# A change to a kernel

A Trainium2 kernel in raw Bass. Each change is traced through the code before it is run; then its result is given, and at the end why.

## The inputs

From the reference program:

~~~python
kernel_name = 'mk_vit_tower_d2_tok_img256_r4_281842'
~~~

The reference program's inputs, by name, type and shape:

~~~text
x: float32 [16, 64, 128, 64]
L0_tok_W: float32 [64, 1152]
L0_attn_qkv_w: float32 [192, 64]
L0_attn_qkv_b: float32 [192]
L0_attn_proj_w: float32 [64, 64]
L0_attn_proj_b: float32 [64]
L0_attn_bias_table: float32 [104]
L0_ffn_route_id: int32 [64]
L0_ffn_Wi: float32 [128, 64]
L0_ffn_bi: float32 [128]
L0_ffn_Wr: float32 [2, 16, 128, 128]
L0_ffn_br: float32 [2, 16, 128]
L0_ffn_Ws: float32 [2, 1, 128, 128]
L0_ffn_bs: float32 [2, 1, 128]
L0_ffn_Wo: float32 [64, 128]
L0_ffn_bo: float32 [64]
L1_attn_qkv_w: float32 [192, 64]
L1_attn_proj_w: float32 [64, 64]
L1_attn_proj_b: float32 [64]
L1_ffn_Wg: float32 [64, 8]
L1_ffn_bg: float32 [8]
L1_ffn_W1: float32 [8, 64, 128]
L1_ffn_b1: float32 [8, 128]
L1_ffn_W2: float32 [8, 128, 64]
L1_ffn_b2: float32 [8, 64]
~~~

## The kernel

This version passes the check below. Parts that the changes do not touch are left out, as marked.

~~~python
from contextlib import ExitStack
import concourse.bass as bass
from concourse import mybir
F32 = mybir.dt.float32
BF16 = mybir.dt.bfloat16
I32 = mybir.dt.int32
ALU = mybir.AluOpType
ACT = mybir.ActivationFunctionType
AX = mybir.AxisListType
B, C, T, V_LEN = 16, 64, 128, 64
N_TOK = 1024
P = 128
JT = N_TOK // P
H, HD = 8, 8
HID = 128
E = 8
G = 4
EPS = 1e-5
PARTS = 3
PROD = PARTS * PARTS * HD
WINDOW = 7
K_MAX = 96
K_NAT = 96
K_ALL = K_MAX + PARTS
UNITS = 16
HEAD_GROUPS = [(0, 1, 2, 3, 4, 5, 6, 7)]
ROWS_H = 0
HEADS = 4
SUPER = 32
SUPERS = 4
N_ACC = SUPERS // 2
LEAD = 14
TURN = 5
RING_USES = SUPER + 1
TILES = 8
ATTN = SUPERS * SUPER
DMA_QK = (PARTS + 1) * PARTS * 16
DMA_MAX = HEADS * 16
N_TILES = 2 * B * ATTN
FAR = 2.0 ** 100
SIDE_BANKS = {
    "TOKA": ((1,), (0,)), "TOKB": ((0,),), "TOKC": ((0,),), "TR": ((0,),), "QK": ((0, 1),), "QV": ((0, 1),),
    "CT": ((0,), (1,)), "OTR": ((0,),), "PROJ": ((0, 1),), "H1": ((0, 1),), "L0": ((0,), (1,)),
    "L1": ((0,), (1,)), "WO": ((0,),), "GATE": ((0, 1),), "MT": ((0,),), "OUT": ((0,),), "FY0": ((1,),),
}
class Lin:
    def __init__(self, k, c):
        self.k, self.c = k, c
    def __add__(self, n):
        return Lin(self.k + n.k, self.c + n.c) if isinstance(n, Lin) else Lin(self.k, self.c + n)
    __radd__ = __add__
    def __sub__(self, n):
        return self + (-n)
    def __mul__(self, n):
        return Lin(self.k * n, self.c * n)
    __rmul__ = __mul__
def side_parts(stages):
    for name, b, *more in stages:
        n = max(len(SIDE_BANKS.get(name, ())), 1)
        for k in range(n):
            yield (name, b, k, k == n - 1, *more)
def buffer_of(a, b):
    if isinstance(b, int):
        if (a, b) == (0, 0):
            return 1
        if (a, b) == (1, B - 1):
            return 0
    return a
def loads_before(a, b):
    if isinstance(b, int):
        if (a, b) == (0, 0):
            return 0
        if (a, b) == (1, B - 1):
            return b
    return b - 1 if a == 0 else b + 1
def tiles_before_free(a, b):
    if a == 0:
        return 0 if isinstance(b, int) and b == 0 else (2 * b - 2) * ATTN
    return 2 * b * ATTN if isinstance(b, int) and b == B - 1 else (2 * b + 1) * ATTN
def side_schedule(r, f1, f2, f3, first=False, last=False):
    at = {n: [] for n in range(2 * ATTN)}
    def put(n, name, b, *more, every=2):
        for k, part in enumerate(side_parts([(name, b, *more)])):
            at[n + every * k].append(part)
    def middle_of(b, n):
        for dn, name, *more in ((0, "CT"), (5, "OTR"), (8, "PROJ", 0), (11, "LN1", "a"),
                                (17, "LN2", "a"), (18, "BO"), (25, "TR", "a"), (28, "H1"), (32, "L0"),
                                (38, "L1"), (44, "WO"), (47, "LN1", "1"), (53, "LN2", "1"),
                                (61, "TR", "1"), (64, "QK", 1), (68, "QV", 1)):
            put(n + dn, name, b, *more)
    def short_middle_of(b, n):
        for dn, name, *more in ((0, "CT"), (4, "OTR"), (6, "PROJ", 0), (8, "LN1", "a"),
                                (12, "LN2", "a"), (12, "BO"), (18, "TR", "a"), (20, "H1"), (22, "L0"),
                                (26, "L1"), (30, "WO"), (32, "LN1", "1"), (36, "LN2", "1"),
                                (42, "TR", "1"), (44, "QK", 1), (46, "QV", 1), (54, "SCR", 1),
                                (54, "VC", 1), (58, "RL", 1)):
            put(n + dn, name, b, *more)
    if first:
        put(0, "ZK", 1)
        short_middle_of(r, 4)
        put(72, "HO0", r + 1)
    else:
        put(2, "SCR", r, 1)
        put(3, "VC", r, 1)
        put(16, "RL", r, 1)
    if f2:
        put(4, "LX", r + 2, 0)
    if f1:
        put(4, "CT", r - 1)
        put(10, "OTR", r - 1)
        put(13, "PROJ", r - 1, 1)
        put(16, "LN1", r - 1, "m")
        put(22, "LN2", r - 1, "m")
        put(30, "TR", r - 1, "m")
        put(33, "GATE", r - 1)
        put(40, "RANK", r - 1)
        put(44, "MT", r - 1)
        put(48, "FW", r - 1)
        for k in range(E + 1):
            put(51 + 3 * k, f"FY{k}", r - 1)
        put(82, "OUT", r - 1)
    if f2:
        put(78, "TOKA", r + 2)
        put(83, "LX", r + 2, 1)
        put(97, "TOKB", r + 2)
        put(102, "TOKC", r + 2)
        put(105, "LN1", r + 2, "0")
        put(111, "LN2", r + 2, "0")
        put(119, "TR", r + 2, "0")
        put(122, "QK", r + 2, 0)
        put(126, "QV", r + 2, 0)
        put(131, "VC", r + 2, 0)
        put(135, "SCR", r + 2, 0)
        put(140, "RL", r + 2, 0)
        put(232, "HO0", r + 2)
    if f3:
        put(96, "WCL", r + 1)
        put(120, "WCA", r + 1)
        if last:
            put(130, "ZK", 0)
            short_middle_of(r + 1, 135)
        else:
            middle_of(r + 1, 133)
    put(150, "HO1", r)
    for parts in at.values():
        banks = [bk for x in parts if x[0] in SIDE_BANKS for bk in SIDE_BANKS[x[0]][x[2]]]
        assert len(banks) == len(set(banks)), parts
    return at
def program_phases():
    start = [("TOKA", 0), ("LX", 0, 1), ("TOKB", 0), ("TOKC", 0), ("LN1", 0, "0"),
             ("LN2", 0, "0"), ("TR", 0, "0"), ("QK", 0, 0), ("QV", 0, 0), ("SCR", 0, 0),
             ("VC", 0, 0), ("RL", 0, 0), ("HO0", 0)]
    first = {n: [] for n in range(ATTN)}
    for n, *stages in ((0, ("LX", 1, 0)), (8, ("TOKA", 1), ("LX", 1, 1)), (16, ("TOKB", 1)),
                       (20, ("TOKC", 1)), (24, ("LN1", 1, "0")), (30, ("LN2", 1, "0")),
                       (38, ("TR", 1, "0")), (44, ("QK", 1, 0), ("WCL", 0)), (50, ("QV", 1, 0)),
                       (54, ("SCR", 1, 0), ("VC", 1, 0)), (62, ("RL", 1, 0)), (80, ("WCA", 0))):
        for k, part in enumerate(side_parts(stages)):
            first[n + 2 * k].append(part)
    ending = side_schedule(B - 1, True, False, False)
    last = {n: [] for n in range(ATTN)}
    end = []
    for n in sorted(ending):
        for x in ending[n]:
            if x[0] in ("SCR", "VC", "RL"):
                continue
            if n < ATTN:
                last[n].append(x)
            else:
                end.append(x)
    f1 = side_schedule(B, True, False, False)
    end += [x for n in sorted(f1) for x in f1[n] if x[0] not in ("SCR", "VC", "RL", "HO1")]
    return [
        ("serial", None, 0, list(side_parts(start))),
        ("first", None, 0, first),
        ("pair", 0, ATTN, side_schedule(0, False, True, True, first=True)),
        ("pair", 1, 3 * ATTN, side_schedule(1, True, True, True)),
        *(("pair", r, ATTN + 2 * ATTN * r, side_schedule(r, True, True, True)) for r in range(2, B - 2)),
        ("pair", B - 2, ATTN + 2 * ATTN * (B - 2), side_schedule(B - 2, True, False, True, last=True)),
        ("last", None, ATTN * (2 * B - 1), last),
        ("serial", None, 0, end),
    ]
LOOP_FROM, LOOP_TO = 2, B - 2
def side_counts(side, before):
    found, now = {}, dict(before)
    steps = side if isinstance(side, dict) else {0: side}
    for s in sorted(steps):
        for n, (name, _, k, is_last, *_) in enumerate(steps[s]):
            found[s, n] = dict(now)
            if is_last:
                now[name] = now.get(name, 0) + 1
            if name in SIDE_BANKS:
                for bk in SIDE_BANKS[name][k]:
                    now[f"bank{bk}"] = now.get(f"bank{bk}", 0) + 1
    return found, now
NAMES = ["LX", "TOKA", "TOKB", "TOKC", "LN1", "LN2", "TR", "QK", "QV", "SCR", "VC", "RL", "HO0", "HO1",
         "CT", "OTR", "ZK", "PROJ", "BO", "H1", "L0", "L1", "WO", "GATE", "RANK", "MT", "OUT", "WCL", "WCA",
         "bank0", "bank1", "FW"] + [f"FY{k}" for k in range(E + 1)]
def counted_phases():
# ... lines 200 to 210 left out
    return out
def super_of(kind, it, q):
    n = q // SUPERS
    if kind == "first":
        a, b = 0, n
    elif kind == "last":
        a, b = 1, B - 1 + n
    elif n == 0:
        a, b = 0, it + 1
    elif n == 1:
        a, b = 1, it
    else:
        a, b = (1, B - 1) if isinstance(it, int) and it == B - 2 else (0, it + 2)
    return a, b, q % 2, q % SUPERS // 2
def before_phase(kind, it):
    if kind == "first":
        return None
    if kind == "last":
        return 1, B - 2
    return (0, 0) if isinstance(it, int) and it == 0 else (1, it - 1)
def tower_kernel(nc, x, w_dft, dft, const, onehot, qk_w, v_w, pw, qk_scale, wi, routed, shared, wo, bo,
                 table, route, wg, w1, b2, w2, out):
    with ExitStack() as ctx:
        def sb(name, shape, dt=F32):
            return ctx.enter_context(nc.sbuf_tensor(name, shape, dt))
        def bank(name):
            return ctx.enter_context(nc.psum_tensor(name, [P, 512], F32))
        def sem(name):
            return ctx.enter_context(nc.semaphore(name))
        QA = [sb(f"q_rows{a}", [K_ALL, H, N_TOK], BF16) for a in (0, 1)]
        KA = [sb(f"k_rows{a}", [K_ALL, H, N_TOK], BF16) for a in (0, 1)]
        VZ = [sb(f"v_padded{a}", [P, JT, H, 32]) for a in (0, 1)]
# ... lines 243 to 247 left out
        mrow = sb("max_rows", [PARTS * 4 * HEADS, 2, P], BF16)
# ... lines 249 to 254 left out
        XT = sb("ln_rows", [P, 512])
        Vn = sb("v_natural", [P, JT, 64])
        rec = sb("reciprocals", [P, 2, 4, H])
        OT = sb("attn_or_mask_rows", [P, 512])
        MTf = OT
        WC = sb("group_weights", [P, G, 2, HID + 1])
        WS = sb("shared_weights", [P, 2, HID + 1])
        HE = sb("hidden", [P, E, N_TOK])
        AB, QF = HE[:, 4, :], HE[:, 5, :]
        PT = HE[:, 6:8, :].rearrange("p e n -> p (e n)").bitcast(BF16)[:, 0:PARTS * N_TOK]\
# ... lines 265 to 271 left out
        CT = sb("const", [P, P + 200])
# ... lines 273 to 279 left out
        WQK = [sb(f"w_qk{a}", [P, P]) for a in (0, 1)]
        WV = [sb(f"w_v{a}", [P, 64]) for a in (0, 1)]
        WP = [sb(f"w_proj{a}", [P, 64]) for a in (0, 1)]
# ... lines 283 to 289 left out
        MS = sb("mask_far", [P, E, HID], BF16)
        WI = sb("w_in", [P, HID])
        WO = sb("w_out", [P, 64])
        bob = sb("b_out", [P, 64])
        WG = sb("w_gate", [P, E])
# ... lines 295 to 300 left out
        scr = [nc.dram_tensor(f"q_scratch{a}", (PARTS, 64, N_TOK), BF16, kind="Internal").ap()
               for a in (0, 1)]
        scr_k = [nc.dram_tensor(f"k_scratch{a}", (H, PARTS, HD, N_TOK), BF16, kind="Internal").ap()
                 for a in (0, 1)]
        NAT = [bank("nat0"), bank("nat1"), bank("nat2")]
        ST = [bank("st0"), bank("st1")]
        ACC = bank("acc")
        SIDE = [bank("side0"), bank("side1")]
# ... lines 309 to 311 left out
        nat_ready, nat_free, negm_ready = sem("nat_ready"), sem("nat_free"), sem("negm_ready")
        mchain, parts_ready, keys_clear = sem("mchain"), sem("parts_ready"), sem("keys_clear")
        maxrow_in = [sem("maxrow_in0"), sem("maxrow_in1")]
        st_ready, exp_done, pv_done = sem("st_ready"), sem("exp_done"), sem("pv_done")
# ... lines 316 to 321 left out
        qk_act, split_p, vn_ready, vc_done = sem("qk_act"), sem("split_p"), sem("vn_ready"), sem("vc_done")
        scr_out = sem("scr_out")
        qk_in = [sem("qk_in0"), sem("qk_in1")]
# ... lines 325 to 331 left out
        PHASES = counted_phases()
        block = ctx.enter_context(nc.Block())
        def counter(reg):
            def at(n):
                if isinstance(n, Lin):
                    if n.k:
                        assert n.k * LOOP_FROM + n.c > 0 and n.k > 0, (n.k, n.c)
                        return reg[0] * n.k + n.c
                    n = n.c
                return max(n, 0)
            return at
        def run_phases(eng, reg, body):
            for kind, it, n0, side, found in PHASES:
                if kind == "loop":
                    with eng.Fori(LOOP_FROM, LOOP_TO) as r:
                        reg[0] = r
                        body("pair", it, n0, side, found)
                else:
                    body(kind, it, n0, side, found)
        def over(n, d):
            return Lin(n.k // d, n.c // d) if isinstance(n, Lin) else n // d
        def n_tiles(kind):
            return 2 * ATTN if kind == "pair" else ATTN
        def vc_index(a, b):
            if a == 1:
                return 2 * b + 3 if isinstance(b, Lin) or b < B - 1 else 2 * b + 2
            return 2 * b if isinstance(b, Lin) or b > 0 else 1
        HALVES = (slice(0, 64), slice(64, P))
        ON = sq
        N_SET_DMA = [0]
        SET_DVE, SET_POOL, SET_PE, SET_ACT = 14, 8, 2, 0
        @block.sync
        def _(eng):
            reg = [None]
            at = counter(reg)
            def alone(_):
                eng.sem_inc(sp_passed, 1)
            n_dma = [0]
            def load(dst, src, done=s_dma):
                eng.dma_start(dst, src).then_inc(done, 16)
                n_dma[0] += 16 if done is s_dma else 0
            def load_x(b, half):
                item = x[b if isinstance(b, int) else reg[0] * b.k + b.c]
                for hh in range(2):
                    eng.dma_start(xt[64 * hh:64 * hh + 64, :, :],
                                  item.rearrange("c (m h j) v -> c m h (j v)", h=2, j=4)
                                  [:, 8 * half:8 * half + 8, hh]).then_inc(x_in, 16)
                if half == 0:
                    for hh in range(2):
                        eng.dma_start(xe[64 * hh:64 * hh + 64, :], item[:, T - 1, :]).then_inc(edge_in, 16)
            load(dftc[:, :], dft, s_dft)
            load(w_low, w_dft[:, 0:32].rearrange("f (a o) c -> f a (o c)", a=2), s_dft)
# ... lines 384 to 390 left out
            load(scl[:, :], qk_scale)
            twice = (slice(0, 64), slice(64, P))
            for half in twice:
                load(WI[half, :], wi[0:64])
                load(WG[half, :], wg[0:64])
                load(W1[half, :, :], w1[0:64])
                for a in (0, 1):
                    load(WQK[a][half, :], qk_w[a, 0:64])
                    load(WV[a][half, :], v_w[a, 0:64])
                    for c in range(HEADS):
                        for g in range(2):
                            row, head = half.start + HD * (2 * c + g), HD * (HEADS * g + c)
                            load(WP[a][row:row + HD, :], pw[a, head:head + HD])
            load(WO[:, :], wo)
            load(bob[:, :], bo.unsqueeze(0).to_broadcast([P, 64]))
            load(WS[:, :, :], shared)
            load(W2[:, :, :], w2)
            load(bi[:, :], wi[64].unsqueeze(1))
            load(bg[:, :], wg[64:65].to_broadcast([P, E]))
            for e in range(E):
                load(b1[:, e:e + 1], w1[64, e].unsqueeze(1))
            for a in (0, 1):
                load(bqk[a][:, :], qk_w[a, 64].unsqueeze(1))
                load(bv[a][:, :], v_w[a, 64:65].to_broadcast([P, 64]))
                load(bp[a][:, :], pw[a, 64:65].to_broadcast([P, 64]))
            load(routes[:, :], route.unsqueeze(0))
            N_SET_DMA[0] = n_dma[0]
            eng.wait_ge(s_dve, SET_DVE)
            eng.wait_ge(s_pool, SET_POOL)
            for half in twice:
                load(B2[half.start + E:half.start + 2 * E, :], b2[0:E])
            hot = h0c[0:2 * WINDOW, :, :].rearrange("p j c -> p (j c)").bitcast(BF16)
            for a in (1, 0):
                for s in range(PARTS):
                    row = PROD + WINDOW * s
                    load(QA[a][row:row + WINDOW, :, :],
                         hot[0:WINDOW, :].unsqueeze(1).to_broadcast([WINDOW, H, N_TOK]))
                    load(KA[a][row:row + WINDOW, :, :],
                         PT[0:WINDOW, s, :].unsqueeze(1).to_broadcast([WINDOW, H, N_TOK]))
            N_SET_DMA.append(n_dma[0])
            eng.wait_ge(s_dma, n_dma[0])
            def side_stage(stage, n):
                name, b, _, _, *more = stage
                if name == "LX":
                    half = more[0]
                    alone(eng.wait_ge(x_used, at(2 * b + half)))
                    load_x(b, half)
                elif name == "SCR":
                    u = buffer_of(more[0], b)
                    alone(eng.wait_ge(split_p, at(4 * (n["SCR"] + 1))))
                    alone(eng.wait_ge(qk_in[u], at(DMA_QK * loads_before(more[0], b))))
                    eng.dma_start(scr[u].rearrange("i p n -> p i n"), PT[0:64, :, :]).then_inc(scr_out, 16)
                    for j in range(PARTS):
                        eng.dma_start(scr_k[u][:, j], PT[64:P, j, :]).then_inc(scr_out, 16)
                elif name == "RL":
                    a = more[0]
                    u = buffer_of(a, b)
                    alone(eng.wait_ge(scr_out, at(16 * (1 + PARTS) * (n["RL"] + 1))))
                    alone(eng.wait_ge(st_ready, at(tiles_before_free(a, b))))
                    if a == 1 and isinstance(b, int) and b in (0, B - 1):
                        alone(eng.wait_ge(keys_clear, 1 if b == 0 else 2))
                    for i in range(PARTS):
                        rows = slice(PARTS * HD * i, PARTS * HD * (i + 1))
                        for j in range(PARTS):
                            row = PARTS * HD * i + HD * j
                            eng.dma_start(QA[u][row:row + HD, :, :],
                                          scr[u][i, 0:64, :].rearrange("(h d) n -> d h n", d=HD))\
                                .then_inc(qk_in[u], 16)
                        eng.dma_start(KA[u][rows, :, :],
                                      scr_k[u].rearrange("h j d n -> (j d) h n")).then_inc(qk_in[u], 16)
                elif name == "WCL":
                    alone(eng.wait_ge(hid_ready, at(6 * b)))
                    for g in range(G):
                        idx = b * G + g if isinstance(b, int) else reg[0] * (b.k * G) + (b.c * G + g)
                        e = eng.value_load(routes[0:1, bass.ds(idx, 1)], min_val=0, max_val=15)
                        eng.dma_start(WC[:, g, :, :], routed[bass.ds(e, 1)].squeeze(0)).then_inc(wc_in, 16)
                elif name == "OUT":
                    item = b if isinstance(b, int) else reg[0] * b.k + b.c
                    alone(eng.wait_ge(out_ready, at(b + 1)))
                    eng.dma_start(out[item].rearrange("(p j) d -> p j d", j=JT), ot[:, :, :])\
                        .then_inc(out_dma, 16)
            def body(kind, it, n0, side, found):
                if kind == "serial":
                    for k, stage in enumerate(side):
                        side_stage(stage, found[0, k])
                    return
                for n in range(n_tiles(kind)):
                    for k, stage in enumerate(side[n]):
                        side_stage(stage, found[n, k])
            run_phases(eng, reg, body)
            alone(eng.wait_ge(out_dma, at(16 * B)))
        @block.tensor
        def _(eng):
            reg = [None]
            at = counter(reg)
            eng.wait_ge(s_dft, 48)
            for part, w in enumerate((w_low, HE[0:18, 0:2, :])):
                wv = w.rearrange("f a (o c) -> f a o c", c=64)
                for o in range(32):
                    for c in (0, 64):
                        mm = eng.matmul(SIDE[part][c:c + 64, o * 16:o * 16 + 16], wv[:, o // 16, o % 16, :],
                                        dftc[:, :], start=(o == 0), stop=True, skip_group_check=True)
                mm.then_inc(s_pe, 1)
            eng.wait_ge(s_dma, N_SET_DMA[0])
            for a in range(2):
                mm = eng.matmul(NAT[a][0:WINDOW, :], T3[:, :], prob[0:WINDOW, a, :], start=True, stop=True)
                mm.then_inc(s_pe, 1)
            eng.wait_ge(s_dve, SET_DVE)
            eng.wait_ge(s_pool, SET_POOL)
            eng.wait_ge(s_dma, N_SET_DMA[1])
            def side_bank(n, k, use=0, passed=None):
                eng.wait_ge(side_free[k], at(n[f"bank{k}"] + use))
                if passed is not None:
                    eng.sem_inc(passed, 1)
                return SIDE[k]
            def natural(n, rows, w, cols):
                both = side_bank(n, 0), side_bank(n, 1)
                for j in range(4):
                    for par, half in enumerate(HALVES):
                        mm = eng.matmul(both[par][:, j * cols:j * cols + cols], rows[half, j * P:j * P + P],
                                        w[half, :], start=(j == 0), stop=True, skip_group_check=True)
                        if j == 3:
                            mm.then_inc(side_full[par], 1)
            def tok_block(n, dst, cols, rhs):
                for j in range(4):
                    mm = eng.matmul(dst[:, 0:cols], Wf[:, j, :, :].rearrange("p a o -> p (a o)"), rhs(j),
                                    start=(j == 0), stop=(j == 3))
                return mm
            def side_stage(stage, n, tile, slot):
                name, b, k, is_last, *more = stage
                if name in ("TOKA", "TOKB"):
                    half = name == "TOKB"
                    eng.wait_ge(x_in, at(32 * (2 * b + half + 1)))
                    if name == "TOKA" and k == 0:
                        eng.wait_ge(edge_in, at(32 * (b + 1)))
                        tok_block(n, side_bank(n, 1), 64, lambda j: xe[:, :]).then_inc(side_full[1], 1)
# ... lines 527 to 608 left out
                elif name == "FW":
# ... lines 610 to 612 left out
                    for e in range(E):
                        both = SIDE if e % 2 == 0 else (ST[slot % 2], ST[(slot + 1) % 2])
                        if e == 1:
                            eng.wait_ge(exp_done, at(tile))
                        elif e > 1:
                            eng.wait_ge(he_ready, at(2 * E * b + 2 * (e - 1)))
# ... lines 619 to 637 left out
                elif name == "OUT":
# ... lines 639 to 643 left out
                    mm.then_inc(side_full[0], 1)
            def turn(n0, q, last=False):
                place = 0 if last else TURN
                v = over(n0, SUPER) + q
                eng.wait_ge(parts_ready, at(v))
                eng.wait_ge(nat_free, at(RING_USES * v + place - len(NAT) + 1))
                eng.matmul(NAT[place % len(NAT)][0:PARTS * 4 * HEADS, 0:P],
                           mpart[:, (q - 1) % 2, :, :, :].rearrange("p h i q -> p (h i q)"),
                           ident_b[:, :], start=True, stop=True).then_inc(nat_ready, 1)
            def nat(kind, it, n0, m):
                q, j = m // SUPER, m % SUPER
                a, b, g, half = super_of(kind, it, q)
                u = buffer_of(a, b)
                if q % SUPERS == 0 and j == 0:
                    eng.wait_ge(qk_in[u], at(DMA_QK * (loads_before(a, b) + 1)))
                place = j + (j >= TURN)
                eng.wait_ge(nat_free, at(RING_USES * (over(n0, SUPER) + q) + place - len(NAT) + 1))
                h, c, kh = HEADS * g + j // 8, half * 512 + j % 8 // 2 * P, j % 2
                eng.matmul(NAT[place % len(NAT)][:, :], QA[u][0:K_NAT, h, c:c + P],
                           KA[u][0:K_NAT, h, kh * 512:kh * 512 + 512], start=True, stop=True)\
                    .then_inc(nat_ready, 1)
            def hidden_out(side, found, n, back):
                for name, b, *_ in side.get(n, ()):
                    if name == "FW":
                        eng.wait_ge(he_ready, at(2 * E * (b + 1) - back))
            def scores(kind, it, n0, n, side, found):
                q, i = n // SUPER, n % SUPER
                a, b, g, half = super_of(kind, it, q)
                u = buffer_of(a, b)
                if i == 0:
                    eng.wait_ge(maxrow_in[q % 2], at(DMA_MAX * (over(n0, 2 * SUPER) + q // 2 + 1)))
                eng.wait_ge(exp_done, at(n0 + n - 1))
                hidden_out(side, found, n, 1)
                hidden_out(side, found, n - 1, 0)
                t, h = i // HEADS, HEADS * g + i % HEADS
                eng.matmul(ST[n % 2][:, :], KA[u][0:K_ALL, h, t * P:t * P + P],
                           QA[u][0:K_ALL, h, half * 512:half * 512 + 512], start=True, stop=True)\
                    .then_inc(st_ready, 1)
            def pv(a, b, g, n0, first_tile):
                t = first_tile % SUPER // HEADS
                q = first_tile // SUPER
                if t == 0 and g == 0:
                    eng.wait_ge(acc_free, at(over(n0, 2 * SUPER) + q // 2))
                    if q % SUPERS == 0:
                        eng.wait_ge(vc_done, at(vc_index(a, b)))
                eng.wait_ge(exp_done, at(n0 + first_tile + HEADS))
                for hh in range(HEADS):
                    mm = eng.matmul(ACC[32 * hh:32 * hh + 32, :], VZ[buffer_of(a, b)][:, t, HEADS * g + hh, :],
# ... lines 692 to 694 left out
                mm.then_inc(pv_done, 1)
            def body(kind, it, n0, side, found):
                if kind == "serial":
                    for k, stage in enumerate(side):
# ... lines 699 to 730 left out
        def _(eng):
# ... lines 732 to 736 left out
            def full(n, k, use=0):
                eng.wait_ge(side_full[k], at(n[f"bank{k}"] + use + 1))
                return SIDE[k]
            by_patch = AB[:, :].rearrange("p (j v n) -> p j v n", j=JT, n=2)
            def by_parity(tile, par):
                return tile.rearrange("p (j a q) -> p a j q", j=4, a=2)[:, par]
            def half_patches(bk, half):
                v = bk[:, :].rearrange("p (m v) -> p m v", m=8)
                eng.activation(by_patch[0:64, :, :, half], v[0:64], ACT.Copy)
                if half == 1:
                    eng.activation(by_patch[64:P, JT - 1, :, 0], v[64:P, 0, :], ACT.Copy)
                return eng.activation(by_patch[64:P, 0:JT - 1, :, half], v[64:P, 1:8, :], ACT.Copy)
            def side_stage(stage, n):
                name, b, k, is_last, *more = stage
                if name == "TOKA" and k == 0:
# ... lines 752 to 774 left out
                elif name == "QK":
                    eng.wait_ge(split_p, at(4 * n["QK"]))
                    eng.wait_ge(y_ready, at(n["FY8"]))
                    for par in range(2):
                        bk = full(n, par)
                        eng.activation(by_parity(QF, par), bk[:, :].rearrange("p (j q) -> p j q", j=4),
                                       ACT.Identity, bias=bqk[more[0]][:, 0:1], scale=scl[:, 0:1])\
                            .then_inc(side_free[par], 1)
                elif name == "OTR":
# ... lines 784 to 800 left out
                elif name in ("L0", "L1"):
                    ll = int(name[1])
                    if ll == 0:
                        eng.wait_ge(wc_ready, at(b + 1))
# ... lines 805 to 811 left out
                                             ACT.Relu, bias=WC[:, g, ll, HID:HID + 1])
                    ins.then_inc(side_free[k], 1)
                    eng.wait_ge(side_free[k], at(n[f"bank{k}"] + 1))
                    eng.sem_inc(hid_ready, 1)
                elif name == "MT":
                    eng.wait_ge(hres, at(n["PROJ"]))
                    bk = full(n, 0)
                    eng.activation(MTf[:, :], bk[:, :], ACT.Copy)
                    eng.activation(MTb[:, :], bk[:, :], ACT.Copy).then_inc(side_free[0], 1)
                    eng.wait_ge(side_free[0], at(n["bank0"] + 1))
                    eng.sem_inc(mt_ready, 1)
            def hidden(b, n, slot):
                eng.wait_ge(h1n_ready, at(n["WO"]))
                eng.wait_ge(y_ready, at(b))
                eng.wait_ge(h0n_ready, at(n["TOKC"]))
                eng.wait_ge(scr_out, at(16 * (1 + PARTS) * n["QK"]))
                for e in range(E):
                    both = SIDE if e % 2 == 0 else (ST[slot % 2], ST[(slot + 1) % 2])
                    for par in range(2):
                        eng.wait_ge(fw_ready, at(2 * E * b + 2 * e + par + 1))
                        eng.activation(HE[:, e, par * 512:par * 512 + 512], both[par][:, :], ACT.Gelu,
                                       bias=b1[:, e:e + 1]).then_inc(he_ready, 1)
                eng.wait_ge(he_ready, at(2 * E * (b + 1)))
                eng.sem_inc(xt_used, 1)
            def max_dma(kind, it, n0, q, last=False):
                a, b, g, half = super_of(kind, it, q)
                v0 = over(n0, SUPER)
                turn = RING_USES * (v0 + q + 1) + (0 if last else TURN)
                eng.wait_ge(nat_free, at(turn + 1))
                for hh in range(HEADS):
                    eng.dma_start(QA[buffer_of(a, b)][K_MAX:K_ALL, HEADS * g + hh, half * 512:half * 512 + 512],
                                  mrow[4 * PARTS * hh:4 * PARTS * hh + 4 * PARTS, q % 2, :])\
                        .then_inc(maxrow_in[q % 2], 16)
            def acc_out(half, n0, q):
                if q % SUPERS == 1:
                    eng.wait_ge(tail_d, at(2 * (over(n0, ATTN) + q // SUPERS)))
                eng.wait_ge(pv_done, at(over(n0 + SUPER * (q + 1), HEADS)))
                eng.activation(acc_sb[:, half * 512:half * 512 + 512], ACC[:, :], ACT.Copy)\
                    .then_inc(acc_free, 1)
            def body(kind, it, n0, side, found):
                if kind == "serial":
                    for k, stage in enumerate(side):
                        if stage[0] == "FW":
                            hidden(stage[1], found[0, k], 0)
                        side_stage(stage, found[0, k])
                    return
                if kind == "first":
                    max_dma(kind, it, n0, 0)
                for n in range(n_tiles(kind)):
                    ahead = n + SUPER + LEAD
                    if ahead % SUPER == TURN + 2:
                        q = ahead // SUPER - 1
                        if kind != "last" or q < SUPERS:
                            max_dma(kind, it, n0, q, last=(kind == "last" and q == SUPERS - 1))
                    for k, stage in enumerate(side[n]):
                        if stage[0] == "FW":
                            hidden(stage[1], found[n, k], n)
                    eng.wait_ge(st_ready, at(n0 + n + 1))
                    if n % HEADS == 0:
                        eng.wait_ge(pv_done, at(over(n0 + n - HEADS, HEADS)))
                    eng.activation(prob[:, n % TILES, :], ST[n % 2][:, :], ACT.Exp).then_inc(exp_done, 1)
                    if n % (2 * SUPER) == 2:
                        q = n // SUPER - 1
                        if q >= 0:
                            acc_out(q % SUPERS // 2, n0, q)
                        elif kind != "first":
                            acc_out(1, n0, q)
                    for k, stage in enumerate(side[n]):
                        side_stage(stage, found[n, k])
                if kind == "last":
                    acc_out(1, n0, SUPERS - 1)
            run_phases(eng, reg, body)
        @block.vector
        def _(eng):
            reg = [None]
            at = counter(reg)
            done = [0]
            def step(ins):
                ins.then_inc(s_dve, 1)
                done[0] += 1
                eng.wait_ge(s_dve, done[0])
            for tile in (QA[0], KA[0]):
                ins = eng.memset(tile[64:K_ALL, :, :], 0.0)
            step(ins)
            step(eng.memset(KA[0][K_MAX:K_ALL, :, :], 1.0))
            eng.wait_ge(s_dma, N_SET_DMA[0])
            eng.wait_ge(s_pe, 2)
            for part in range(2):
                for hh in range(2):
                    src = SIDE[part][64 * hh:64 * hh + 64, :].rearrange("c (o a p) -> c a o p", a=2, p=8)
                    for a in range(2):
                        ins = eng.tensor_copy(
                            Wf[64 * hh:64 * hh + 64, :, a, 32 * part:32 * part + 32].rearrange("c j o -> c o j"),
                            src[:, a, :, 4 * hh:4 * hh + 4])
            step(ins)
            eng.tensor_copy(h0c[0:2 * WINDOW, :, :].rearrange("p j c -> p (j c)").bitcast(BF16),
# ... lines 908 to 914 left out
            for half in HALVES:
                for e in range(E):
                    at_e = slice(half.start, half.start + E)
                    ins = eng.tensor_scalar(MS[at_e, e, :],
                                            ident[at_e, half.start + e:half.start + e + 1].to_broadcast([E, HID]),
# ... lines 920 to 937 left out
            def full(n, k, use=0):
                eng.wait_ge(side_full[k], at(n[f"bank{k}"] + use + 1))
                return SIDE[k]
            def nat3(bk):
                return bk[:, :].rearrange("p (j c) -> p j c", j=JT)
            def nat4(bk, cols):
                return bk[:, 0:4 * cols].rearrange("p (j c) -> p j c", j=4)
            def passed_both(n):
                for par in range(2):
                    eng.wait_ge(side_free[par], at(n[f"bank{par}"] + 1))
            def side_stage(stage, n):
                name, b, k, is_last, *more = stage
                if name == "ZK":
                    eng.wait_ge(st_ready, ATTN if b == 1 else ATTN * (2 * B - 2))
                    eng.memset(KA[b][64:K_MAX, :, :], 0.0).then_inc(keys_clear, 1)
                elif name == "TOKC":
                    eng.wait_ge(ho0, at(b))
# ... lines 955 to 995 left out
                elif name == "PROJ":
                    h, turn = (h0c, ho0) if more[0] == 0 else (h1c, ho1)
                    eng.wait_ge(turn, at(b + 1))
                    for par in range(2):
                        bk = full(n, par)
# ... lines 1001 to 1039 left out
                elif name == "OUT":
# ... lines 1041 to 1044 left out
                    eng.sem_inc(out_ready, 1)
            def rows_out(n0, q, last=False):
                place = 0 if last else TURN
                use = RING_USES * (over(n0, SUPER) + q) + place
                eng.wait_ge(maxrow_in[(q - 1) % 2], at(DMA_MAX * (over(n0, 2 * SUPER) + (q - 1) // 2)))
                eng.wait_ge(nat_ready, at(use + 1))
                eng.tensor_copy(mrow[:, (q - 1) % 2, :], NAT[place % len(NAT)][0:PARTS * 4 * HEADS, 0:P])\
                    .then_inc(nat_free, 1)
            def reduce_tile(n0, m):
                q, j = m // SUPER, m % SUPER
                place = j + (j >= TURN)
                eng.wait_ge(nat_ready, at(RING_USES * (over(n0, SUPER) + q) + place + 1))
                if j == 0:
                    eng.wait_ge(negm_ready, at(over(n0, SUPER) + q - 1))
                eng.tensor_reduce(mx[:, q % 2, j // 8, j % 8 // 2, j % 2:j % 2 + 1], NAT[place % len(NAT)][:, :],
                                  AX.X, ALU.max).then_inc(nat_free, 1)
            def super_max(n0, q):
                v = over(n0, SUPER) + q
                eng.wait_ge(nat_free, at(RING_USES * (v + 1)))
                eng.wait_ge(parts_ready, at(v - 1))
                eng.tensor_reduce(neg_max[:, q % 2, :, :], mx[:, q % 2, :, :, :], AX.X, ALU.max, negate=True)\
                    .then_inc(negm_ready, 1)
            def body(kind, it, n0, side, found):
                if kind == "serial":
                    for k, stage in enumerate(side):
# ... lines 1070 to 1091 left out
        def _(eng):
            reg = [None]
            at = counter(reg)
            def alone(_):
                eng.sem_inc(pool_passed, 1)
            n_set = [0]
            def clear(ap, value=0.0):
                eng.memset(ap, value).then_inc(s_pool, 1)
                n_set[0] += 1
                eng.wait_ge(s_pool, n_set[0])
# ... lines 1102 to 1114 left out
            def wide(col):
                return ln_s[:, col, :].unsqueeze(2).to_broadcast([P, JT, 64])
            def side_stage(stage, n):
                name, b, _, is_last, *more = stage
                if not is_last:
# ... lines 1120 to 1141 left out
                elif name == "QK":
                    q = n["QK"]
                    for par in range(2):
                        alone(eng.wait_ge(side_free[par], at(n[f"bank{par}"] + 1)))
                    alone(eng.wait_ge(scr_out, at(16 * (1 + PARTS) * q)))
                    eng.tensor_scalar(PT[:, 0, :], QF[:, :], 1.0, 0.0, ALU.mult, ALU.add).then_inc(split_p, 1)
                    alone(eng.wait_ge(split_p, at(4 * q + 1)))
                    eng.tensor_tensor(QF[:, :], QF[:, :], PT[:, 0, :], ALU.subtract).then_inc(split_p, 1)
                    alone(eng.wait_ge(split_p, at(4 * q + 2)))
                    eng.tensor_scalar(PT[:, 1, :], QF[:, :], 1.0, 0.0, ALU.mult, ALU.add).then_inc(split_p, 1)
                    alone(eng.wait_ge(split_p, at(4 * q + 3)))
                    eng.tensor_tensor(PT[:, 2, :], QF[:, :], PT[:, 1, :], ALU.subtract).then_inc(split_p, 1)
                elif name == "VC":
                    a = more[0]
                    alone(eng.wait_ge(vn_ready, at(n["VC"] + 1)))
                    alone(eng.wait_ge(pv_done, at(over(tiles_before_free(a, b), HEADS))))
                    for g in range(2):
                        heads = slice(HEADS * g, HEADS * g + HEADS)
# ... lines 1160 to 1191 left out
            def split_max(n0, q):
                v = over(n0, SUPER) + q
                alone(eng.wait_ge(negm_ready, at(v + 1)))
                alone(eng.wait_ge(nat_ready, at(RING_USES * (v - 1) + TURN + 1)))
                p, nm, rs = mpart[:, q % 2], neg_max[:, q % 2, :, :], mres[:, q % 2, :, :]
                eng.tensor_scalar(p[:, :, 0, :], nm, 1.0, 0.0, ALU.mult, ALU.add).then_inc(mchain, 1)
                alone(eng.wait_ge(mchain, at(3 * v + 1)))
                eng.tensor_tensor(rs, nm, p[:, :, 0, :], ALU.subtract).then_inc(mchain, 1)
                alone(eng.wait_ge(mchain, at(3 * v + 2)))
                eng.tensor_scalar(p[:, :, 1, :], rs, 1.0, 0.0, ALU.mult, ALU.add).then_inc(mchain, 1)
                alone(eng.wait_ge(mchain, at(3 * v + 3)))
                eng.tensor_tensor(p[:, :, 2, :], rs, p[:, :, 1, :], ALU.subtract).then_inc(parts_ready, 1)
            def body(kind, it, n0, side, found):
                if kind == "serial":
                    for k, stage in enumerate(side):
# ... lines 1207 to 1218 left out
def kernel(**inputs):
# ... lines 1220 to 1224 left out
    f = np.float32
    def rows(*parts, n=P):
        m = np.concatenate([np.asarray(p, f).reshape(-1, p.shape[-1]) for p in parts])
        return np.concatenate([m, np.zeros((n - m.shape[0], m.shape[1]), f)])
# ... lines 1229 to 1249 left out
    arrays["const"] = np.concatenate(
        [eye, *comb, np.tile(low, (P, 1)), np.tile(upp, (P, 1)), eye[:, 0:64] + eye[:, 64:128],
# ... lines 1252 to 1275 left out
    aps = {k: nc.dram_tensor(f"in_{k}", v.shape, _mybir.dt.from_np(v.dtype), kind="ExternalInput").ap()
           for k, v in arrays.items()}
    result = nc.dram_tensor("out_h", (B, N_TOK, 64), F32, kind="ExternalOutput").ap()
# ... lines 1279 to 1282 left out
~~~

## The check

Each version is built for the chip and then run in the instruction-level simulator with its race detector on. The run must end, and the outputs must be finite and agree with the reference within bounds. A version can fail by a data race, a semaphore race, a deadlock, NaN or inf, wrong values, a read of memory that it has not written, or a refusal by the build. The simulator fills memory that was never written with NaN and refuses most reads of bytes that still belong to an earlier tile. The race detector takes semaphore waits and drains, with what follows from them, as order. Queue order serves between TensorE's matmuls and transposes, except in the row-tile case below; on another engine it does not order a compute instruction's write after an earlier compute instruction's read, whatever the distance. It also counts as data races, when nothing orders them, two engines on one PSUM bank and 32-partition quadrant, reads included; two matmuls from different row tiles of one tiling mode into one bank and quadrant; and two Pool instructions in which different Q7 cores both read or both write the same 16 partitions, the cores being counted from each operand's start partition. A wait on an engine's compute instruction covers its earlier compute instructions. Most reads of SBUF or PSUM bytes last written under another tensor's name are refused, padding included.

## Change 1, to the kernel above

~~~diff
--- before.py
+++ after.py
@@ -56,7 +56,7 @@
     __rmul__ = __mul__
 def side_parts(stages):
     for name, b, *more in stages:
-        n = max(len(SIDE_BANKS.get(name, ())), 1)
+        n = {"RL": 4 * PARTS, "SCR": 1 + PARTS}.get(name, max(len(SIDE_BANKS.get(name, ())), 1))
         for k in range(n):
             yield (name, b, k, k == n - 1, *more)
 def buffer_of(a, b):
@@ -429,34 +429,47 @@
                          PT[0:WINDOW, s, :].unsqueeze(1).to_broadcast([WINDOW, H, N_TOK]))
             N_SET_DMA.append(n_dma[0])
             eng.wait_ge(s_dma, n_dma[0])
-            def side_stage(stage, n):
-                name, b, _, _, *more = stage
+            def max_dma(kind, it, n0, q, last=False):
+                a, b, g, half = super_of(kind, it, q)
+                v0 = over(n0, SUPER)
+                turn = RING_USES * (v0 + q + 1) + (0 if last else TURN)
+                alone(eng.wait_ge(nat_free, at(turn + 1)))
+                for hh in range(HEADS):
+                    eng.dma_start(QA[buffer_of(a, b)][K_MAX:K_ALL, HEADS * g + hh, half * 512:half * 512 + 512],
+                                  mrow[4 * PARTS * hh:4 * PARTS * hh + 4 * PARTS, q % 2, :])\
+                        .then_inc(maxrow_in[q % 2], 16)
+            def side_stage(stage, n, tile=0):
+                name, b, k, _, *more = stage
+                if name in ("RL", "SCR") and tile:
+                    alone(eng.wait_ge(st_ready, tile))
                 if name == "LX":
                     half = more[0]
                     alone(eng.wait_ge(x_used, at(2 * b + half)))
                     load_x(b, half)
                 elif name == "SCR":
                     u = buffer_of(more[0], b)
-                    alone(eng.wait_ge(split_p, at(4 * (n["SCR"] + 1))))
-                    alone(eng.wait_ge(qk_in[u], at(DMA_QK * loads_before(more[0], b))))
-                    eng.dma_start(scr[u].rearrange("i p n -> p i n"), PT[0:64, :, :]).then_inc(scr_out, 16)
-                    for j in range(PARTS):
-                        eng.dma_start(scr_k[u][:, j], PT[64:P, j, :]).then_inc(scr_out, 16)
+                    if k == 0:
+                        alone(eng.wait_ge(split_p, at(4 * (n["SCR"] + 1))))
+                        alone(eng.wait_ge(qk_in[u], at(DMA_QK * loads_before(more[0], b))))
+                        eng.dma_start(scr[u].rearrange("i p n -> p i n"), PT[0:64, :, :]).then_inc(scr_out, 16)
+                    else:
+                        eng.dma_start(scr_k[u][:, k - 1], PT[64:P, k - 1, :]).then_inc(scr_out, 16)
                 elif name == "RL":
                     a = more[0]
                     u = buffer_of(a, b)
-                    alone(eng.wait_ge(scr_out, at(16 * (1 + PARTS) * (n["RL"] + 1))))
-                    alone(eng.wait_ge(st_ready, at(tiles_before_free(a, b))))
-                    if a == 1 and isinstance(b, int) and b in (0, B - 1):
-                        alone(eng.wait_ge(keys_clear, 1 if b == 0 else 2))
-                    for i in range(PARTS):
-                        rows = slice(PARTS * HD * i, PARTS * HD * (i + 1))
-                        for j in range(PARTS):
-                            row = PARTS * HD * i + HD * j
-                            eng.dma_start(QA[u][row:row + HD, :, :],
-                                          scr[u][i, 0:64, :].rearrange("(h d) n -> d h n", d=HD))\
-                                .then_inc(qk_in[u], 16)
-                        eng.dma_start(KA[u][rows, :, :],
+                    if k == 0:
+                        alone(eng.wait_ge(scr_out, at(16 * (1 + PARTS) * (n["RL"] + 1))))
+                        alone(eng.wait_ge(st_ready, at(tiles_before_free(a, b))))
+                        if a == 1 and b in (0, B - 1):
+                            alone(eng.wait_ge(keys_clear, 1 if b == 0 else 2))
+                    i, j = k // (PARTS + 1), k % (PARTS + 1)
+                    if j < PARTS:
+                        row = PARTS * HD * i + HD * j
+                        eng.dma_start(QA[u][row:row + HD, :, :],
+                                      scr[u][i, 0:64, :].rearrange("(h d) n -> d h n", d=HD))\
+                            .then_inc(qk_in[u], 16)
+                    else:
+                        eng.dma_start(KA[u][PARTS * HD * i:PARTS * HD * (i + 1), :, :],
                                       scr_k[u].rearrange("h j d n -> (j d) h n")).then_inc(qk_in[u], 16)
                 elif name == "WCL":
                     alone(eng.wait_ge(hid_ready, at(6 * b)))
@@ -474,9 +487,16 @@
                     for k, stage in enumerate(side):
                         side_stage(stage, found[0, k])
                     return
+                if kind == "first":
+                    max_dma(kind, it, n0, 0)
                 for n in range(n_tiles(kind)):
+                    ahead = n + SUPER + LEAD
+                    if ahead % SUPER == TURN:
+                        q = ahead // SUPER - 1
+                        if kind != "last" or q < SUPERS:
+                            max_dma(kind, it, n0, q, last=(kind == "last" and q == SUPERS - 1))
                     for k, stage in enumerate(side[n]):
-                        side_stage(stage, found[n, k])
+                        side_stage(stage, found[n, k], 0 if kind == "last" else n0 + n)
             run_phases(eng, reg, body)
             alone(eng.wait_ge(out_dma, at(16 * B)))
         @block.tensor
@@ -833,15 +853,6 @@
                                        bias=b1[:, e:e + 1]).then_inc(he_ready, 1)
                 eng.wait_ge(he_ready, at(2 * E * (b + 1)))
                 eng.sem_inc(xt_used, 1)
-            def max_dma(kind, it, n0, q, last=False):
-                a, b, g, half = super_of(kind, it, q)
-                v0 = over(n0, SUPER)
-                turn = RING_USES * (v0 + q + 1) + (0 if last else TURN)
-                eng.wait_ge(nat_free, at(turn + 1))
-                for hh in range(HEADS):
-                    eng.dma_start(QA[buffer_of(a, b)][K_MAX:K_ALL, HEADS * g + hh, half * 512:half * 512 + 512],
-                                  mrow[4 * PARTS * hh:4 * PARTS * hh + 4 * PARTS, q % 2, :])\
-                        .then_inc(maxrow_in[q % 2], 16)
             def acc_out(half, n0, q):
                 if q % SUPERS == 1:
                     eng.wait_ge(tail_d, at(2 * (over(n0, ATTN) + q // SUPERS)))
@@ -855,14 +866,7 @@
                             hidden(stage[1], found[0, k], 0)
                         side_stage(stage, found[0, k])
                     return
-                if kind == "first":
-                    max_dma(kind, it, n0, 0)
                 for n in range(n_tiles(kind)):
-                    ahead = n + SUPER + LEAD
-                    if ahead % SUPER == TURN + 2:
-                        q = ahead // SUPER - 1
-                        if kind != "last" or q < SUPERS:
-                            max_dma(kind, it, n0, q, last=(kind == "last" and q == SUPERS - 1))
                     for k, stage in enumerate(side[n]):
                         if stage[0] == "FW":
                             hidden(stage[1], found[n, k], n)
~~~

### Trace

1. Hunks in order.
   - `side_parts`: RL becomes 12 parts and SCR becomes 4, where each was 1. This alters side slots and part counts in the phases that hold SCR or RL.
   - The sync engine gains `max_dma` (`nat_free`, `maxrow_in`, `mrow`, `QA` rows 96 to 98).
   - `side_stage` on sync gains a tile wait on `st_ready`, and SCR and RL issue one DMA per part (`scr`, `scr_k`, `scr_out`, `qk_in`).
   - The sync body calls `max_dma` at `ahead % SUPER == TURN` and passes `n0 + n` as `tile`.
   - The scalar engine loses `max_dma` and its calls, of which the one in the tile loop ran at `TURN + 2`.

2. DMA counts. SCR k=0 writes `scr[u]`, and k=1..3 write `scr_k[u][:, 0..2]`: 4 DMAs, 64 increments, as before. RL k=0..11 gives `i = k // 4`, `j = k % 4`: k=0 is row 0, k=3 is the KA copy for i=0, k=11 the KA copy for i=2. That is 12 DMAs and 192 increments, equal to `DMA_QK = 4*3*16 = 192`. The totals agree.

3. Part counts on other engines. `side_counts` adds to `now[name]` only on `is_last`, so each stage still counts once. The Pool engine shows `if not is_last`; its body and some of the other engines' side_stage lines are left out. Scalar and vector have no printed SCR or RL branch. Nothing more can be concluded there.

4. Serial start. `list(side_parts(start))` puts SCR 0..3, then VC, then RL 0..11. At RL k=0, `n["RL"]` is 0, the wait is `scr_out >= 64`, and all four SCR DMAs have been issued. `tile` is 0, so no tile wait is added. This part proceeds.

5. Phase "first". Entry 54 enumerates SCR and VC together: SCR at 54, 56, 58, 60 and VC at 62. RL runs at 62, 64, ..., 84. RL k=0 at 62 has `n["RL"] = 1` and waits for 128. All SCR parts of item 1 were issued by slot 60, so 64 + 64 = 128 is reachable. The schedule fits below `ATTN = 128`.

6. Moved max-row DMA. The first `max_dma` has v0=0, q=0: it waits `nat_free >= 33 + 5 + 1 = 39`. Afterwards `ahead % 32 == 5` gives n=23, q = 69//32 - 1 = 1, wait 33*2 + 5 + 1 = 72. Place 5 of that turn is the vector `rows_out` copy, which increments `nat_free` on that instruction. The source `mrow` is therefore complete before each DMA. The printed wait `maxrow_in[(q - 1) % 2]` in `rows_out` guards `mrow` reuse. For the QA max rows, `super_of` still picks the same buffer, half and heads. The old half is overwritten only when the next item's maxima are ready; the rest of the order depends on body lines left out. No count disagrees here.

7. Pair 0: can RL k=0 meet its wait, now that SCR is spread over slots? `side_schedule(..., first=True)` calls `short_middle_of(r, 4)`, whose unchanged entries are `(54, "SCR", 1)` and `(58, "RL", 1)`. `put` stores part k at `n + every * k` with `every=2`.
   - SCR parts: slots 58, 60, 62, 64.
   - RL parts: slots 62, 64, ..., 84.
   
   At slot 62 the list holds SCR part 2, then RL part 0. SCR part 3 is not met until slot 64.

8. The wait at slot 62 is `scr_out >= 16 * (1 + PARTS) * (n["RL"] + 1)`. Two RL stages are finished (items 0 and 1 of layer 0), so the threshold is 64*3 = 192. The increments issued are 128 from the two earlier SCR stages and 48 from SCR parts 0, 1, 2: at most 176. The missing 16 come only from `eng.dma_start(scr_k[u][:, k - 1], PT[64:P, k - 1, :])` with k=3, on the same sync program behind this wait. Every printed `scr_out` increment is in the SCR branch of sync. The sync sequencer does not reach it.

9. Could another engine release it? Scalar and Pool only wait on `scr_out`. The DMA page of the Trainium skill states that semaphore waits happen on the issuing sequencer before dispatch, so the fourth DMA cannot be launched past the blocked wait. With sync stopped, the `qk_in` load for layer 1 item 0 never arrives, nor do the later `max_dma` copies at n=87 and after. `scores` waits on `maxrow_in`, so the tensor engine stops, and with it `st_ready` and `exp_done`.

10. Does the same overlap occur elsewhere? With `f2`, SCR is put at 135: slots 135, 137, 139, 141, and RL starts at 140. RL part 0 again precedes SCR part 3, one slot short. With `last=True`, `short_middle_of(r + 1, 135)` gives SCR 189, 191, 193, 195 and RL from 193: the same fault. The non-first entry with SCR at 2..8 and RL at 16 is sound.

11. The added `alone(eng.wait_ge(st_ready, tile))`. At pair 0 slot 62, n0=128, so it asks for `st_ready >= 190`, which the score stream can produce. It also precedes SCR parts and blocks nothing by itself. If `n0` were a `Lin`, which `over` and `at` can take, it would here be passed without `at()`. How `wait_ge` takes such an object is builder behaviour, and `counted_phases` is partly left out. This is a second suspicion that could stop the build, left unresolved.

12. `b in (0, B - 1)` with a `Lin` b: the class defines no `__eq__`, so the result is False, matching the old `isinstance` guard.

13. Weighing. The circular wait in pair 0, slot 62, occurs on every schedule: threshold 192 against 176 issuable, the rest behind the wait on the same queue. The overlap at 140 repeats it. A raw `Lin` could give a build refusal earlier, but rests on unprinted behaviour. The forecast is a hang of the sync engine, with the remaining engines following.

Verdict before the run: it deadlocks (chance of passing: 2 in 100).

### Result

The version deadlocked.

~~~text
DeadlockException: Deadlock detected!
simulate(): machine quiescent with 6 timeline(s) still parked — deadlock:
  Core 0: SP waits for PE, PE waits for SP.
  Core 0: SP is stuck at I-322 (EventSemaphore, just before kernel.py:472): st_ready (Sem114) is 83 and must be >= 84. PE I-4604 (Matmult, kernel.py:699) would add 1, but comes 2 instructions after I-4601, where PE is stuck; 4012 more instructions would add to it.
  Core 0: PE is stuck at I-4601 (EventSemaphore, just before kernel.py:682): qk_in0 (Sem139) is 176 and must be >= 192. SP I-323 (DMACopy, kernel.py:472) would add 16, but comes 1 instruction after I-322, where SP is stuck; 180 more instructions would add to it.
  Core 0: PL is stuck at I-53521 (EventSemaphore, just before kernel.py:1201): negm_ready (Sem108) is 4 and must be >= 5. DVE I-42752 (TensorReduce, kernel.py:1069) would add 1, but comes 36 instructions after I-42683, where DVE is stuck; 123 more instructions would add to it.
  Core 0: DVE is stuck at I-42683 (EventSemaphore, just before kernel.py:1063): nat_ready (Sem106) is 132 and must be >= 133. PE I-4602 (Matmult, kernel.py:682) would add 1, but comes 1 instruction after I-4601, where PE is stuck; 4092 more instructions would add to it.
  Core 0: ACT is stuck at I-30948 (Activation, kernel.py:876): st_ready (Sem114) is 83 and must be >= 84. PE I-4604 (Matmult, kernel.py:699) would add 1, but comes 2 instructions after I-4601, where PE is stuck; 4012 more instructions would add to it.
~~~

## Trying a fix

In phase "first", RL starts at slot 62 and its 12 parts stand two slots apart, so part 11 falls at 84, where the added tile wait asks `st_ready >= 84`. PE has given 83 and waits in `nat` for `qk_in0 >= 192`; 11 parts gave 176. That `nat` is m = 128, likely issued at tile 128 - 32 - 14 = 82. Step 5 tested only against `ATTN`. The `side_parts` line set this off under unchanged strides. A repair must finish RL before 82 and start it after SCR's last part, which steps 7 to 10 show failing in later phases. Stride 1 for both stages supplies this and keeps the spreading; moving starts would need many edits. The raw `tile` of step 11 gets `at()`.

~~~diff
--- before.py
+++ after.py
@@ -82,5 +82,5 @@
     def put(n, name, b, *more, every=2):
         for k, part in enumerate(side_parts([(name, b, *more)])):
-            at[n + every * k].append(part)
+            at[n + (1 if name in ("SCR", "RL") else every) * k].append(part)
     def middle_of(b, n):
         for dn, name, *more in ((0, "CT"), (5, "OTR"), (8, "PROJ", 0), (11, "LN1", "a"),
@@ -157,5 +157,5 @@
                        (54, ("SCR", 1, 0), ("VC", 1, 0)), (62, ("RL", 1, 0)), (80, ("WCA", 0))):
         for k, part in enumerate(side_parts(stages)):
-            first[n + 2 * k].append(part)
+            first[n + (1 if part[0] in ("SCR", "RL") else 2) * k].append(part)
     ending = side_schedule(B - 1, True, False, False)
     last = {n: [] for n in range(ATTN)}
@@ -442,5 +442,5 @@
                 name, b, k, _, *more = stage
                 if name in ("RL", "SCR") and tile:
-                    alone(eng.wait_ge(st_ready, tile))
+                    alone(eng.wait_ge(st_ready, at(tile)))
                 if name == "LX":
                     half = more[0]
~~~

RL ends at slot 73 in "first" and pair 0, 27 or 151 in the middle pairs, and 204 in pair 14, before the needs near 82 and 210. SCR ends at 57, 61, 5, 138 and 192, each before its RL. DMA counts stay 64 and 192. The remaining risk is that `max_dma` now stands behind sync waits such as `out_ready` and `x_used`, whose producers are partly left out; their slots precede the next copy, so a pass is likelier. Chance of passing: 77 in 100.

The patched version passed the check.

The run confirms that the three edits together end the deadlock in the simulator; the patched version was not run on a chip. The patch cures both order faults and keeps the tile waits and `max_dma` on sync, but gives up the two-slot spacing: SCR and RL parts stand one slot apart. No run tested an edit alone, so the need for `at(tile)` is not proven. That PE issues m = 128 at tile 82 rests on left-out lines. The try's "must finish RL before 82" is too strict for the first phase: PE had given 83, so a last tile wait of 83 could be met, and without the tile wait there this circle would not close.

## Why change 1 failed

Two waits deadlock when each one's missing increment is queued behind the other, a rule that the message and the code give. Before the change sync had no tile wait here, and all RL DMAs were issued in one slot, so the whole load never depended on a later score. The second fault, in the code but not reached, has its own rule: a wait cannot count a DMA that stands behind it on the same queue. All SCR DMAs used to be issued in one slot before RL. A chip would hang too, since the sequencer waits before it dispatches a DMA, as the Trainium skill's DMA page states.

The trace in hindsight. The outcome is right but by a wrong cause: the run stops in the first phase, before pair 0. Step 11 decided wrongly: "blocks nothing by itself" does not hold for the same wait in the first phase, where it closes the circle at slot 84. Step 5 checked the end of the schedule against `ATTN`, not against the point where PE needs the load. Step 13's "The circular wait in pair 0, slot 62, occurs on every schedule" is false: SP never gets there.

The arithmetic of steps 7, 8 and 10 holds; that fault is real in the code but was not run. The patched version lacks it: in pair 0 SCR ends at 61 and RL starts at 62, and in the middle pairs SCR ends at 138 and RL starts at 140. Step 11's doubt about a build refusal is settled, since the version was built. Step 3 rested on left-out lines.

To carry over. When one stage of DMAs is spread over slots and each part gains a progress wait, compare the last part's wait value with the point where the consumer, which runs ahead by its lead, needs the whole total. Also check that each producer stage's last part is issued before any wait on the same engine that needs its increment.
